# Reordered per-tile schedule on the Pool, sync and Vector queues of the GroupNorm, patch top-k and scatter kernel

A Trainium2 kernel in raw Bass, reviewed for correctness before it was run.

## The reference

~~~python
import numpy as np
import jax
import jax.numpy as jnp
def _softmax(x, axis=-1):
    return jax.nn.softmax(x, axis=axis)
def _gelu(x):
    return jax.nn.gelu(x, approximate=True)
def _silu(x):
    return jax.nn.silu(x)
def _sigmoid(x):
    return jax.nn.sigmoid(x)
def _layernorm(x, axis=-1, eps=1e-5):
    m = jnp.mean(x, axis=axis, keepdims=True)
    v = jnp.var(x, axis=axis, keepdims=True)
    return (x - m) / jnp.sqrt(v + eps)
def _scatter_add(tgt, idx, src, axis=0):
    return tgt.at[idx].add(src)
def _segment_sum(src, seg, n):
    return jax.ops.segment_sum(src, seg, n)
kernel_name = 'mk_conv_preact_d1_conv_nchw256_e681e6'
def setup_inputs(seed: int = 0):
    np.random.seed(seed)
    _w = jnp.asarray
    def _rec_inputs():
        import jax
        import jax.numpy as jnp
        _gk = jax.random.key(seed)
        x = 1.508e-05 + 1 * jax.random.normal(jax.random.fold_in(_gk, 1), (4, 256, 256, 256), jnp.float32)
        return x
    x = _rec_inputs()
    def _L0_conv_setup():
        import jax, jax.numpy as jnp
        import numpy as np
        N = 4
        C = 256
        H = 256
        W = 256
        P = 32
        W_GRAD = 0.5
        W_ACT = 0.5
        PROP = 0.5
        def _grad_mag(x):
            n, c, h, w = x.shape
            xf = x.reshape(n * c, 1, h, w)
            gx = jnp.array([[[[-1.0, 0.0, 1.0]]]], dtype=x.dtype)
            gy = jnp.array([[[[-1.0], [0.0], [1.0]]]], dtype=x.dtype)
            dn = ('NCHW', 'OIHW', 'NCHW')
            ex = jax.lax.conv_general_dilated(xf, gx, (1, 1), ((0, 0), (1, 1)), dimension_numbers=dn)
            ey = jax.lax.conv_general_dilated(xf, gy, (1, 1), ((1, 1), (0, 0)), dimension_numbers=dn)
            return (jnp.abs(ex) + jnp.abs(ey)).reshape(n, c, h, w)
        key = jax.random.key(seed)
        x = jax.random.normal(key, (N, C, H, W), dtype=jnp.float32)
        return {'x': x}
    _L0_conv_all = _L0_conv_setup()
    _L0_conv_in = {k: v for k, v in _L0_conv_all.items() if k in ()}
    del _L0_conv_all
    return {
        "x": x,
    }
def reference(x):
    import jax
    import jax.numpy as jnp
    def _L0_conv_ref(x):
        import jax, jax.numpy as jnp
        import numpy as np
        N = 4
        C = 256
        H = 256
        W = 256
        P = 32
        W_GRAD = 0.5
        W_ACT = 0.5
        PROP = 0.5
        def _grad_mag(x):
            n, c, h, w = x.shape
            xf = x.reshape(n * c, 1, h, w)
            gx = jnp.array([[[[-1.0, 0.0, 1.0]]]], dtype=x.dtype)
            gy = jnp.array([[[[-1.0], [0.0], [1.0]]]], dtype=x.dtype)
            dn = ('NCHW', 'OIHW', 'NCHW')
            ex = jax.lax.conv_general_dilated(xf, gx, (1, 1), ((0, 0), (1, 1)), dimension_numbers=dn)
            ey = jax.lax.conv_general_dilated(xf, gy, (1, 1), ((1, 1), (0, 0)), dimension_numbers=dn)
            return (jnp.abs(ex) + jnp.abs(ey)).reshape(n, c, h, w)
        n = x.shape[0]
        nh, nw = (H // P, W // P)
        num_patches = nh * nw
        k = max(1, int(PROP * C))
        s = W_GRAD * _grad_mag(x) + W_ACT * jnp.abs(x)
        sp = s.reshape(n, C, nh, P, nw, P).mean(axis=(3, 5))
        sp = sp.reshape(n, C, num_patches)
        order = jnp.argsort(-sp, axis=1)
        ranks = jnp.argsort(order, axis=1)
        mask = (ranks < k).astype(x.dtype)
        mask_sp = mask.reshape(n, C, nh, nw)[:, :, :, None, :, None]
        out = (x.reshape(n, C, nh, P, nw, P) * mask_sp).reshape(n, C, H, W)
        return out
    def _gn(v, G=32, eps=1e-5):
        B_, C_, H_, W_ = v.shape
        g = v.reshape(B_, G, C_ // G, H_, W_)
        m = jnp.mean(g, axis=(2, 3, 4), keepdims=True)
        s = jnp.var(g, axis=(2, 3, 4), keepdims=True)
        return ((g - m) / jnp.sqrt(s + eps)).reshape(v.shape)
    def _ln_c(v, eps=1e-6):
        m = jnp.mean(v, axis=1, keepdims=True)
        s = jnp.var(v, axis=1, keepdims=True)
        return (v - m) / jnp.sqrt(s + eps)
    def _ln_t(v, eps=1e-5):
        m = jnp.mean(v, axis=-1, keepdims=True)
        s = jnp.var(v, axis=-1, keepdims=True)
        return (v - m) / jnp.sqrt(s + eps)
    def _to_tokens(v):
        B_, C_, H_, W_ = v.shape
        return v.reshape(B_, C_, H_ * W_).transpose(0, 2, 1)
    def _from_tokens(t, like):
        B_, C_, H_, W_ = like.shape
        return t.transpose(0, 2, 1).reshape(B_, C_, H_, W_)
    x = x + _L0_conv_ref(_gn(x))
    return x
_drawn_inputs = setup_inputs
def setup_inputs(seed=0):
    import zlib
    import numpy as np
    out = dict(_drawn_inputs(seed))
    spreads = {}
    factors = {}
    for name, (base, spread) in spreads.items():
        noise = np.random.default_rng([zlib.crc32(name.encode()), seed]).standard_normal(out[name].shape)
        drawn = base * np.exp(spread * noise) if base else spread * noise
        out[name] = jnp.asarray(drawn.astype(out[name].dtype))
    for name, factor in factors.items():
        out[name] = (out[name] * factor).astype(out[name].dtype)
    return out
~~~

## The kernel before

This version passed the check below.

~~~python
import concourse.bass as bass
from concourse import mybir
from contextlib import ExitStack
FP32 = mybir.dt.float32
BF16 = mybir.dt.bfloat16
INT32 = mybir.dt.int32
UINT32 = mybir.dt.uint32
ALU = mybir.AluOpType
ACT = mybir.ActivationFunctionType
AX = mybir.AxisListType
IMAGES, CHANNELS, HEIGHT, WIDTH = 4, 256, 256, 256
GROUPS = 32
PATCH = 32
KEPT = CHANNELS // 2
EPS = 1e-5
PARTS = 128
BANDS = HEIGHT // PATCH
COLS = WIDTH // PATCH
TILE_CH = PARTS // BANDS
TILES = CHANNELS // TILE_CH
AREA = PATCH * PATCH
PIX = COLS * AREA
HALF = PIX // 2
HALF_COLS = COLS // 2
GROUP_PARTS = CHANNELS // GROUPS * BANDS
PATCHES = BANDS * COLS
ALL_TILES = IMAGES * TILES
LAST = TILES - 1
RING = 4
BN = 512
CHUNKS = PIX // BN
INSIDE = (PATCH - 2) * PATCH
FIRST_STEP = (CHANNELS - KEPT) // TILE_CH
STEPS = TILES - FIRST_STEP
DENSE_FROM = 12
COPIES = (2, 1, 1, 1, 1, 1, 1, 1, 1, 1, 1, 0, 0, 0, 0, 0)
COPIED_TILES = sum(COPIES) // 2
assert sum(COPIES) % 2 == 0 and COPIED_TILES <= FIRST_STEP
BLOCK = 4
SETS = 3
COLUMNS = STEPS * BANDS
BLOCKS = COLUMNS // BLOCK
STEP_BLOCKS = BANDS // BLOCK
ALL_BLOCKS = IMAGES * BLOCKS
LAG = FIRST_STEP + 2
PE_DOWN = 5
PE_SUMS = PE_DOWN + 1
POOL_DOWN = COLS - PE_DOWN
PLACES = 2
ACROSS = COLS - 1
MISSING = 2 * IMAGES * TILES * PARTS * COLS
ROWS = IMAGES * TILES * PARTS * COLS
LARGER, ENDS, MEANS, ACROSS_LAST, DOWN, CENTRED, ROWS_AT_EDGE, COLUMNS_AT_EDGE = range(8)
KINDS = 8
ORDER = "o0 a0 o1 v0 o2 a1 o3 p0 a2 v1 a3 a4 v2 a5 p1 a6 v3 a7 v4 p2 v5".split()
ORDER_DENSE = ("o0 a0 o1 v0 o2 a1 o3 p0 a2 v1 a3 d0 d1 v2 d2 d3 a4 p1 d4 a5 v3 d5 d6 a6 d7 v4 a7 p2 v5"
               .split())
def dense(tile):
    return tile % TILES >= DENSE_FROM
def dense_until(tile):
    return sum(dense(t) for t in range(tile + 1))
def steps_until(tile):
    return tile // TILES * STEPS + max(0, tile % TILES - FIRST_STEP + 1)
def copied_tile(tile):
    return 0 <= tile - (IMAGES - 1) * TILES < COPIED_TILES
def loads_until(tile):
    return tile // RING + (tile % RING != 0)
def stores_until(tile):
    return sum(0 if copied_tile(t) else 2 if dense(t) else 1 for t in range(tile % RING, tile + 1, RING))
def step_of_block(n):
    return n // BLOCKS * TILES + FIRST_STEP + n % BLOCKS // STEP_BLOCKS
def groupnorm_patch_topk(nc: bass.Bass, x: bass.AP, out: bass.AP):
    ctx = ExitStack()
    with ctx:
        def sb(name, shape, dt=FP32):
            return ctx.enter_context(nc.sbuf_tensor(name, shape, dt))
        def pb(name, shape, dt=FP32):
            return ctx.enter_context(nc.psum_tensor(name, shape, dt))
        def sem(name):
            return ctx.enter_context(nc.semaphore(name))
        ring = [sb(f"ring{b}", [PARTS, PIX]) for b in range(RING)]
        slots = [sb(f"slots{s}", [PARTS, BLOCK * AREA]) for s in range(SETS)]
        place = [sb(f"place{b}", [PARTS, INSIDE]) for b in range(PLACES)]
        edges = sb("edges", [PARTS, COLS, 2, PATCH])
        ends = sb("ends", [PARTS, COLS, PATCH, 2])
        thrown = sb("thrown", [PARTS, AREA], BF16)
        larger = [sb(f"larger{b}", [PARTS, INSIDE], BF16) for b in range(3)]
        plus = sb("plus", [PARTS, PARTS])
        minus = sb("minus", [PARTS, PARTS])
        from_above = sb("from_above", [PARTS, PARTS])
        from_below = sb("from_below", [PARTS, PARTS])
        at_top = sb("at_top", [PARTS, PARTS])
        at_bottom = sb("at_bottom", [PARTS, PARTS])
        averager = sb("averager", [PARTS, PARTS])
        same_channel = sb("same_channel", [PARTS, TILE_CH])
        same_band = sb("same_band", [PARTS, BANDS])
        same_band16 = sb("same_band16", [PARTS, BANDS], BF16)
        minus_half = sb("minus_half", [PARTS, 1])
        place_numbers = sb("place_numbers", [PATCHES, 1], INT32)
        first_row = sb("first_row", [PATCHES, 1])
        group_numbers = sb("group_numbers", [PARTS, 2, TILES], INT32)
        stats = sb("stats", [PARTS, CHUNKS, 6])
        record = [sb(f"record{b}", [PARTS, 3]) for b in range(RING)]
        all_sums = sb("sums", [PARTS, RING, KINDS, COLS])
        sums = [all_sums[:, b] for b in range(RING)]
        totals = sb("totals", [PARTS, COLS])
        spread = sb("spread", [PARTS, 1])
        away = sb("away", [PARTS, 1])
        var = sb("var", [PARTS, 1])
        rstd = sb("rstd", [PARTS, 1])
        newton = sb("newton", [PARTS, 1])
        correction = sb("correction", [PARTS, 1])
        scale = sb("scale", [PARTS, RING])
        factors = sb("factors", [PARTS, 2, 2, TILES])
        by_band = sb("by_band", [PARTS, BANDS, COLS])
        left = sb("left", [PATCHES, CHANNELS])
        largest = sb("largest", [PATCHES, 2, 8])
        picked = sb("picked", [PATCHES, TILE_CH], UINT32)
        picked_row = sb("picked_row", [PATCHES, TILE_CH])
        missing = sb("missing", [PATCHES, TILE_CH])
        picked_at = sb("picked_at", [PATCHES, COLS, TILE_CH])
        chosen = sb("chosen", [PATCHES, TILE_CH, BANDS], BF16)
        rows = sb("rows", [PARTS, COLUMNS], UINT32)
        group = sb("group", [PARTS, BANDS], UINT32)
        one_hot = sb("one_hot", [PARTS, BANDS, 2, TILES])
        selected = sb("selected", [PARTS, BANDS, 2, TILES])
        factor = sb("factor", [PARTS, COLUMNS])
        offset = sb("offset", [PARTS, COLUMNS])
        masked = sb("masked", [PARTS, COLS])
        coef = sb("coef", [PARTS, 2, 2, COLS])
        vertical = [pb(f"vertical{b}", [PARTS, AREA]) for b in range(3)]
        border_bank = pb("border_bank", [PARTS, 2 * WIDTH])
        rank_bank = pb("rank_bank", [PARTS, 512])
        score_bank = rank_bank[0:PATCHES, 0:TILE_CH]
        mask_bank = rank_bank[:, 16:16 + COLS]
        var_bank = rank_bank[:, 24:25]
        mean_bank = rank_bank[:, 25:26]
        picked_bank = rank_bank[:, 32:32 + BANDS]
        table_bank = rank_bank[:, 64:64 + 2 * GROUPS].rearrange("p (h k t) -> p h k t", h=2, k=2)
        constants = sem("constants")
        slots_cleared = sem("slots_cleared")
        first_loaded = [sem(f"first_loaded{k}") for k in range(4)]
        loaded = [sem(f"loaded{b}") for b in range(RING)]
        stored = [sem(f"stored{b}") for b in range(RING)]
        copied = sem("copied")
        stats_ready = sem("stats_ready")
        mean_ready = sem("mean_ready")
        minus_mean_ready = sem("minus_mean_ready")
        border_ready = sem("border_ready")
        border_free = sem("border_free")
        place_ready = sem("place_ready")
        place_free = sem("place_free")
        ends_ready = sem("ends_ready")
        ends_free = sem("ends_free")
        edges_ready = sem("edges_ready")
        edges_free = sem("edges_free")
        vertical_ready = sem("vertical_ready")
        vertical_free = sem("vertical_free")
        centred = sem("centred")
        recorded = sem("recorded")
        spread_ready = sem("spread_ready")
        var_ready = sem("var_ready")
        stable_var_ready = sem("stable_var_ready")
        scale_ready = sem("scale_ready")
        scale_step = sem("scale_step")
        by_band_ready = sem("by_band_ready")
        scores_moved = sem("scores_moved")
        order_ready = sem("order_ready")
        turned = sem("turned")
        rows_ready = sem("rows_ready")
        factors_ready = sem("factors_ready")
        coef_ready = sem("coef_ready")
        dense_finished = sem("dense_finished")
        gathered = [sem(f"gathered{s}") for s in range(SETS)]
        finished = sem("finished")
        scattered = [sem(f"scattered{s}") for s in range(SETS)]
        block = ctx.enter_context(nc.Block())
        CONSTANTS = 25
        x_rows = x.rearrange("t p (w f) -> (t p w) f", w=COLS)
        out_rows = out.rearrange("t p (w f) -> (t p w) f", w=COLS)
        def by_patch(buffer):
            return buffer[:].rearrange("p (w r c) -> p w r c", w=COLS, r=PATCH)
        def patch(buffer, w):
            return buffer[:, w * AREA:(w + 1) * AREA]
        def wait_loaded(engine, tile):
            if tile == 0:
                for part in first_loaded:
                    engine.wait_ge(part, 16)
            else:
                engine.wait_ge(loaded[tile % RING], 16 * loads_until(tile))
        def wait_summed(engine, tile):
            engine.wait_ge(vertical_free, PE_SUMS * (tile + 1))
        def slot(n, j):
            return slots[n % SETS][:, j * AREA:(j + 1) * AREA]
        def column(n, j):
            return n % BLOCKS * BLOCK + j
        def blocks_before(n):
            return n // SETS
        @block.gpsimd
        def _(pool):
            steps = [0]
            def make(ins):
                steps[0] += 1
                ins.then_inc(constants, 1)
                pool.wait_ge(constants, steps[0])
            def diagonal(columns, count, step, base, value):
                make(nc.gpsimd.affine_select(out=columns, in_=columns, compare_op=ALU.not_equal, fill=value,
                                             base=base, pattern=[[-step, count]], channel_multiplier=1))
            def bands(m, band):
                return m[:].rearrange("p (c b) -> p c b", b=BANDS)[:, :, band]
            make(nc.gpsimd.memset(minus_half[:], -0.5))
            make(nc.gpsimd.memset(all_sums[:], 0.0))
            make(nc.gpsimd.memset(factors[:], 0.0))
            make(nc.gpsimd.memset(same_channel[:], 1.0))
            make(nc.gpsimd.memset(averager[:], 0.0))
            make(nc.gpsimd.memset(plus[:], 0.0))
            for m in (minus, from_above, from_below, at_top, at_bottom):
                make(nc.gpsimd.memset(m[:], 0.0))
            for first in range(0, PARTS, GROUP_PARTS):
                make(nc.gpsimd.memset(averager[first:first + GROUP_PARTS, first:first + GROUP_PARTS],
                                      1.0 / GROUP_PARTS))
            diagonal(plus[:], PARTS, 1, 0, 1.0)
            diagonal(minus[:], PARTS, 1, 0, -1.0)
            diagonal(bands(at_top, 0), TILE_CH, BANDS, 0, 1.0)
            diagonal(bands(at_bottom, BANDS - 1), TILE_CH, BANDS, 1 - BANDS, 1.0)
            diagonal(from_above[:], PARTS, 1, 1, -1.0)
            diagonal(from_below[:], PARTS, 1, -1, -1.0)
            make(nc.gpsimd.memset(bands(from_above, 0), 0.0))
            make(nc.gpsimd.memset(bands(from_below, BANDS - 1), 0.0))
            make(nc.gpsimd.affine_select(out=same_channel[:], in_=same_channel[:], compare_op=ALU.is_ge, fill=0.0,
                                         base=0, pattern=[[-BANDS, TILE_CH]], channel_multiplier=1))
            make(nc.gpsimd.affine_select(out=same_channel[:], in_=same_channel[:], compare_op=ALU.is_ge, fill=0.0,
                                         base=BANDS - 1, pattern=[[BANDS, TILE_CH]], channel_multiplier=-1))
            make(nc.gpsimd.iota(place_numbers[:], pattern=[[0, 1]], base=0, channel_multiplier=1))
            make(nc.gpsimd.iota(group_numbers[:], pattern=[[1, 2], [2, TILES]], base=0, channel_multiplier=0))
            assert steps[0] == CONSTANTS, steps[0]
            def difference(tile, k):
                m = POOL_DOWN * tile + k
                if m >= PLACES:
                    pool.wait_ge(place_free, m - PLACES + 1)
                v = patch(ring[tile % RING], PE_DOWN + k)
                nc.gpsimd.tensor_tensor(place[m % PLACES][:], v[:, 2 * PATCH:], v[:, 0:INSIDE], ALU.subtract)\
                    .then_inc(place_ready, 1)
            def end_columns(tile):
                xs = by_patch(ring[tile % RING])
                if tile:
                    pool.wait_ge(ends_free, tile)
                nc.gpsimd.tensor_tensor(ends[:, 0:ACROSS], xs[:, 0:ACROSS, :, 0:2], xs[:, 0:ACROSS, :, PATCH - 2:],
                                        ALU.add).then_inc(ends_ready, 1)
            def columns_at_edge(tile):
                xs = by_patch(ring[tile % RING])
                nm = record[tile % RING][:, 2:3]
                between = edges[:].rearrange("p w k r -> p (w k r)")[:, PATCH:(2 * COLS - 1) * PATCH]
                if tile:
                    pool.wait_ge(edges_free, tile)
                nc.gpsimd.tensor_tensor(between.rearrange("p (w k r) -> p w r k", k=2, r=PATCH),
                                        xs[:, 1:, :, 0:2], xs[:, 0:COLS - 1, :, PATCH - 2:], ALU.subtract)
                nc.gpsimd.tensor_tensor(edges[:, 0, 0, :], xs[:, 0, :, 1], nm.broadcast_to([PARTS, PATCH]), ALU.add)
                nc.gpsimd.tensor_tensor(edges[:, COLS - 1, 1, :], xs[:, COLS - 1, :, PATCH - 2],
                                        nm.broadcast_to([PARTS, PATCH]), ALU.add).then_inc(edges_ready, 1)
            def gather_block(n):
                pool.wait_ge(rows_ready, steps_until(step_of_block(n)))
                if n >= SETS:
                    pool.wait_ge(scattered[n % SETS], 16 * BLOCK * blocks_before(n))
                for j in range(BLOCK):
                    row = rows[:, column(n, j):column(n, j) + 1]
                    nc.gpsimd.indirect_dma_start(slot(n, j), None, x_rows,
                                                 bass.IndirectOffsetOnAxis(ap=row, axis=0), bounds_check=ROWS - 1,
                                                 oob_is_err=False).then_inc(gathered[n % SETS], 16)
            def scatter_block(n):
                image, last = n // BLOCKS, step_of_block(n)
                if n % STEP_BLOCKS == 0:
                    stored_first = [t for t in range(last + 1) if t < last or not dense(t)]
                    for b in range(RING):
                        pool.wait_ge(stored[b], 16 * stores_until([t for t in stored_first if t % RING == b][-1]))
                    if n == BLOCKS * (IMAGES - 1):
                        pool.wait_ge(copied, 16 * sum(COPIES))
                pool.wait_ge(finished, n + 1)
                for j in range(BLOCK):
                    row = rows[:, column(n, j):column(n, j) + 1]
                    nc.gpsimd.indirect_dma_start(out_rows, bass.IndirectOffsetOnAxis(ap=row, axis=0),
                                                 slot(n, j), None, bounds_check=ROWS - 1,
                                                 oob_is_err=False).then_inc(scattered[n % SETS], 16)
            scale_steps = [0]
            def then(ins):
                scale_steps[0] += 1
                ins.then_inc(scale_step, 1)
                pool.wait_ge(scale_step, scale_steps[0])
            def partition_spread(tile):
                part_mean, part_var, nm = (record[tile % RING][:, k:k + 1] for k in range(3))
                pool.wait_ge(minus_mean_ready, tile + 1)
                then(nc.gpsimd.tensor_tensor(away[:], part_mean, nm, ALU.add))
                then(nc.gpsimd.tensor_tensor(newton[:], away[:], away[:], ALU.mult))
                nc.gpsimd.tensor_tensor(spread[:], newton[:], part_var, ALU.add).then_inc(spread_ready, 1)
            def scales(tile):
                nm = record[tile % RING][:, 2:3]
                now = scale[:, tile % RING:tile % RING + 1]
                made = factors[:, tile // TILES % 2, :, tile % TILES:tile % TILES + 1]
                pool.wait_ge(stable_var_ready, tile + 1)
                then(nc.gpsimd.tensor_tensor(rstd[:], var[:], minus_half[:], ALU.pow))
                then(nc.gpsimd.tensor_tensor(newton[:], rstd[:], rstd[:], ALU.mult))
                then(nc.gpsimd.tensor_tensor(correction[:], newton[:], var[:], ALU.mult))
                then(nc.gpsimd.tensor_scalar(newton[:], correction[:], -0.5, 1.5, ALU.mult, ALU.add))
                then(nc.gpsimd.tensor_tensor(now, rstd[:], newton[:], ALU.mult))
                nc.gpsimd.tensor_scalar(made[:, 0], now, 1.0, 1.0, ALU.mult, ALU.add)
                nc.gpsimd.tensor_tensor(made[:, 1], now, nm, ALU.mult).then_inc(scale_ready, 1)
            for tile in range(ALL_TILES):
                n = tile - LAG
                wait_loaded(pool, tile)
                partition_spread(tile)
                difference(tile, 0)
                if n >= 2:
                    scatter_block(n - 2)
                if n >= 0:
                    gather_block(n)
                scales(tile)
                end_columns(tile)
                difference(tile, 1)
                columns_at_edge(tile)
                difference(tile, 2)
                if tile == 1:
                    for s in range(SETS):
                        nc.gpsimd.memset(slots[s][:], 0.0).then_inc(slots_cleared, 1)
                    pool.wait_ge(slots_cleared, SETS)
            scatter_block(ALL_TILES - LAG - 2)
            for n in range(ALL_TILES - LAG, ALL_BLOCKS):
                gather_block(n)
                scatter_block(n - 1)
            scatter_block(ALL_BLOCKS - 1)
        @block.sync
        def _(sp):
            def load_tile(tile):
                b = tile % RING
                if tile >= RING:
                    before = tile - RING
                    sp.wait_ge(place_ready, POOL_DOWN * (before + 1))
                    sp.wait_ge(edges_free, before + 1)
                    wait_summed(sp, before)
                    sp.wait_ge(stored[b], 16 * stores_until(before))
                sp.dma_start(ring[b][:], x[tile]).then_inc(loaded[b], 16)
            def store_tile(tile):
                wait_loaded(sp, tile)
                sp.dma_start(out[tile], ring[tile % RING][:]).then_inc(stored[tile % RING], 16)
            def store_finished(tile):
                for h in range(2):
                    sp.wait_ge(dense_finished, 2 * (dense_until(tile) - 1) + h + 1)
                    sp.dma_start(out[tile, :, h * HALF:(h + 1) * HALF],
                                 ring[tile % RING][:, h * HALF:(h + 1) * HALF]).then_inc(stored[tile % RING], 16)
            copies = [(TILES * (IMAGES - 1) + h // 2, h % 2) for h in range(sum(COPIES))]
            def copy_half():
                tile, h = copies.pop(0)
                pixels = slice(h * HALF, (h + 1) * HALF)
                sp.dma_start(out[tile, :, pixels], x[tile, :, pixels]).then_inc(copied, 16)
            for quarter, signal in enumerate(first_loaded):
                part = slice(quarter * PIX // 4, (quarter + 1) * PIX // 4)
                sp.dma_start(ring[0][:, part], x[0, :, part]).then_inc(signal, 16)
            for tile in range(1, RING):
                load_tile(tile)
            for tile in range(ALL_TILES):
                if not (dense(tile) or copied_tile(tile)):
                    store_tile(tile)
                if tile < TILES:
                    for _ in range(COPIES[tile]):
                        copy_half()
                if tile and dense(tile - 1):
                    store_finished(tile - 1)
                if RING <= tile + RING - 1 < ALL_TILES:
                    load_tile(tile + RING - 1)
            store_finished(ALL_TILES - 1)
            for b in range(RING):
                sp.wait_ge(stored[b], 16 * stores_until(ALL_TILES - RING + b))
            for s in range(SETS):
                sp.wait_ge(scattered[s], 16 * BLOCK * len(range(s, ALL_BLOCKS, SETS)))
            sp.wait_ge(copied, 16 * sum(COPIES))
        @block.tensor
        def _(pe):
            def mean(tile):
                pe.wait_ge(stats_ready, tile + 1)
                nc.tensor.matmul(mean_bank, averager[:], record[tile % RING][:, 0:1], start=True, stop=True)\
                    .then_inc(mean_ready, 1)
            def variance(tile):
                pe.wait_ge(spread_ready, tile + 1)
                nc.tensor.matmul(var_bank, averager[:], spread[:], start=True, stop=True).then_inc(var_ready, 1)
            def rows_at_edge(tile):
                xs = by_patch(ring[tile % RING])
                beyond = record[tile % RING][:, 2:3].broadcast_to([PARTS, WIDTH])
                top, bottom = border_bank[:, 0:WIDTH], border_bank[:, WIDTH:]
                if tile:
                    pe.wait_ge(border_free, tile)
                nc.tensor.matmul(border_bank[:], plus[:],
                                 xs.rearrange("p w r c -> p r w c")[:, 1:PATCH - 1:PATCH - 3],
                                 start=True, stop=False)
                nc.tensor.matmul(top, from_above[:], xs[:, :, PATCH - 1, :], start=False, stop=False)
                nc.tensor.matmul(bottom, from_below[:], xs[:, :, 0, :], start=False, stop=False)
                nc.tensor.matmul(top, at_top[:], beyond, start=False, stop=False)
                nc.tensor.matmul(bottom, at_bottom[:], beyond, start=False, stop=True).then_inc(border_ready, 1)
            def inner(tile, k):
                m = PE_SUMS * tile + k
                v = vertical[m % 3]
                if m >= 3:
                    pe.wait_ge(vertical_free, m - 2)
                for h in range(2):
                    if k < PE_DOWN:
                        xs = patch(ring[tile % RING], k)
                        first, end = ((0, AREA // 2), (AREA // 2, INSIDE))[h]
                        to, a, b = v[:, first:end], xs[:, first + 2 * PATCH:end + 2 * PATCH], xs[:, first:end]
                    else:
                        xs = by_patch(ring[tile % RING])[:, ACROSS, h * PATCH // 2:(h + 1) * PATCH // 2]
                        to = v[:, h * AREA // 2:h * AREA // 2 + INSIDE // 2]
                        a, b = xs[:, :, 2:], xs[:, :, 0:PATCH - 2]
                    nc.tensor.matmul(to, plus[:], a, start=True, stop=False)
                    done = nc.tensor.matmul(to, minus[:], b, start=False, stop=True)
                done.then_inc(vertical_ready, 1)
            def move_scores(tile):
                pe.wait_ge(by_band_ready, tile + 1)
                nc.tensor.matmul(score_bank, by_band[:].rearrange("p b w -> p (b w)"), same_channel[:],
                                 start=True, stop=True).then_inc(scores_moved, 1)
            def turn_order(tile):
                pe.wait_ge(order_ready, steps_until(tile))
                if dense(tile):
                    nc.tensor.matmul(mask_bank, chosen[:].rearrange("p c b -> p (c b)"), same_band16[0:PATCHES, :],
                                     start=True, stop=True)
                nc.tensor.matmul(picked_bank, picked_at[:].rearrange("p w k -> p (w k)"),
                                 same_channel[0:PATCHES, 0:BANDS], start=True, stop=True)
                for h in range(2):
                    first = h * GROUP_PARTS
                    last = nc.tensor.matmul(table_bank[:, h, :, 0:tile % TILES + 1],
                                            plus[:, first:first + 1].broadcast_to([PARTS, PARTS]),
                                            factors[:, tile // TILES % 2, :, 0:tile % TILES + 1],
                                            start=True, stop=True)
                last.then_inc(turned, 1)
            def turn_if_step(tile):
                if tile >= 0 and tile % TILES >= FIRST_STEP:
                    turn_order(tile)
            pe.wait_ge(constants, CONSTANTS)
            mean(0)
            for tile in range(ALL_TILES):
                wait_loaded(pe, tile)
                variance(tile)
                inner(tile, 0)
                if tile:
                    move_scores(tile - 1)
                inner(tile, 1)
                turn_if_step(tile - 1)
                inner(tile, 2)
                rows_at_edge(tile)
                inner(tile, 3)
                inner(tile, 4)
                if tile + 1 < ALL_TILES:
                    mean(tile + 1)
                inner(tile, 5)
            move_scores(ALL_TILES - 1)
            turn_if_step(ALL_TILES - 1)
        @block.scalar
        def _(act):
            def finish_place(n, j):
                q = column(n, j)
                if j == 0:
                    act.wait_ge(gathered[n % SETS], 16 * BLOCK * (blocks_before(n) + 1))
                    act.wait_ge(factors_ready, steps_until(step_of_block(n)))
                done = nc.scalar.activation(slot(n, j), slot(n, j), ACT.Identity, scale=factor[:, q:q + 1],
                                            bias=offset[:, q:q + 1])
                if j == BLOCK - 1:
                    done.then_inc(finished, 1)
            def finish_dense(tile, w):
                if w == 0:
                    act.wait_ge(coef_ready, dense_until(tile))
                v = patch(ring[tile % RING], w)
                made = coef[:, tile % 2]
                done = nc.scalar.activation(v, v, ACT.Identity, scale=made[:, 0, w:w + 1], bias=made[:, 1, w:w + 1])
                if w % HALF_COLS == HALF_COLS - 1:
                    done.then_inc(dense_finished, 1)
            def sums_of(tile, steps):
                r = tile % RING
                n = tile - LAG - 1
                buffer = ring[r]
                assert steps[-1] == f"v{PE_SUMS - 1}"
                if tile >= RING:
                    act.wait_ge(recorded, tile - RING + 1)
                for one in steps:
                    kind, k = one[0], int(one[1:])
                    if kind == "p":
                        m = POOL_DOWN * tile + k
                        w = PE_DOWN + k
                        act.wait_ge(place_ready, m + 1)
                        v = place[m % PLACES][:]
                        nc.scalar.activation(v, v, ACT.Abs, accum_out=sums[r][:, DOWN, w:w + 1])\
                            .then_inc(place_free, 1)
                    elif kind == "v":
                        m = PE_SUMS * tile + k
                        act.wait_ge(vertical_ready, m + 1)
                        if k < PE_DOWN:
                            v, to = vertical[m % 3][:, 0:INSIDE], sums[r][:, DOWN, k:k + 1]
                        else:
                            v = vertical[m % 3][:].rearrange("p (h f) -> p h f", h=2)[:, :, 0:INSIDE // 2]
                            to = sums[r][:, ACROSS_LAST, ACROSS:COLS]
                        nc.scalar.activation(v, v, ACT.Abs, accum_out=to).then_inc(vertical_free, 1)
                    elif kind == "a":
                        if k == 0:
                            act.wait_ge(minus_mean_ready, tile + 1)
                        if tile or k:
                            act.wait_ge(centred, COLS * tile + k)
                        nc.scalar.activation(thrown[:], patch(buffer, k), ACT.Abs, bias=record[r][:, 2:3],
                                             accum_out=sums[r][:, CENTRED, k:k + 1]).then_inc(centred, 1)
                    elif kind == "o":
                        if n >= 0:
                            finish_place(n, k)
                    else:
                        finish_dense(tile - 1, k)
            act.wait_ge(constants, CONSTANTS)
            for tile in range(ALL_TILES):
                sums_of(tile, ORDER_DENSE if tile and dense(tile - 1) else ORDER)
            for j in range(BLOCK):
                finish_place(ALL_TILES - LAG - 1, j)
            for w in range(COLS):
                finish_dense(ALL_TILES - 1, w)
            for n in range(ALL_TILES - LAG, ALL_BLOCKS):
                for j in range(BLOCK):
                    finish_place(n, j)
        @block.vector
        def _(dve):
            def settle():
                dve.drain()
            def statistics(tile, part):
                if tile >= ALL_TILES:
                    return
                buffer, r = ring[tile % RING], tile % RING
                if tile == 0:
                    dve.wait_ge(first_loaded[part], 16)
                elif part == 0:
                    wait_loaded(dve, tile)
                for k in range(part * CHUNKS // 4, (part + 1) * CHUNKS // 4):
                    nc.vector.bn_stats(stats[:, k, :], buffer[:, k * BN:(k + 1) * BN])
                if part == 3:
                    settle()
                    nc.vector.bn_aggr(record[r][:, 0:2], stats[:]).then_inc(stats_ready, 1)
                    nc.vector.tensor_reduce(sums[r][:, MEANS, 0:ACROSS],
                                            stats[:].rearrange("p (w k) (e s) -> p w k e s", k=2, e=2)
                                            [:, 0:ACROSS, :, :, 1], AX.XY, ALU.add)
            def minus_mean(tile):
                if tile < ALL_TILES:
                    dve.wait_ge(mean_ready, tile + 1)
                    nc.vector.tensor_scalar(record[tile % RING][:, 2:3], mean_bank, -1.0, None, ALU.mult)\
                        .then_inc(minus_mean_ready, 1)
            def inner_across(tile, patches):
                xs = by_patch(ring[tile % RING])
                settle()
                for w in patches:
                    nc.vector.scalar_tensor_tensor(out=larger[w % 3][:].rearrange("p (r c) -> p r c", r=PATCH),
                                                   in0=xs[:, w, :, 2:], scalar=0.0, in1=xs[:, w, :, 0:PATCH - 2],
                                                   op0=ALU.add, op1=ALU.max,
                                                   accum_out=sums[tile % RING][:, LARGER, w:w + 1])
            def end_columns(tile):
                dve.wait_ge(ends_ready, tile + 1)
                nc.vector.tensor_reduce(sums[tile % RING][:, ENDS, 0:ACROSS], ends[:, 0:ACROSS], AX.XY, ALU.add)\
                    .then_inc(ends_free, 1)
            def columns_at_edge(tile):
                dve.wait_ge(edges_ready, tile + 1)
                nc.vector.tensor_reduce(sums[tile % RING][:, COLUMNS_AT_EDGE, :], edges[:], AX.XY, ALU.add,
                                        apply_absolute_value=True).then_inc(edges_free, 1)
            def rows_at_edge(tile):
                dve.wait_ge(border_ready, tile + 1)
                nc.vector.tensor_reduce(sums[tile % RING][:, ROWS_AT_EDGE, :],
                                        border_bank[:].rearrange("p (a w c) -> p w a c", a=2, w=COLS), AX.XY, ALU.add,
                                        apply_absolute_value=True).then_inc(border_free, 1)
            def stable_variance(tile):
                dve.wait_ge(var_ready, tile + 1)
                if tile:
                    dve.wait_ge(scale_ready, tile)
                nc.vector.tensor_scalar(var[:], var_bank, EPS, None, ALU.add).then_inc(stable_var_ready, 1)
            def weigh(tile, kind, weight):
                these = sums[tile % RING][:, kind, 0:ACROSS]
                nc.vector.tensor_scalar(these, these, weight, None, ALU.mult)
            def total(tile):
                wait_summed(dve, tile)
                nc.vector.tensor_reduce(totals[:], sums[tile % RING].rearrange("p k w -> p w k"), AX.X, ALU.add)\
                    .then_inc(recorded, 1)
            def score(tile):
                r = tile % RING
                settle()
                dve.wait_ge(scale_ready, tile + 1)
                nc.vector.scalar_tensor_tensor(out=by_band[:],
                                               in0=totals[:].unsqueeze(1).broadcast_to([PARTS, BANDS, COLS]),
                                               scalar=scale[:, r:r + 1],
                                               in1=same_band[:].unsqueeze(2).broadcast_to([PARTS, BANDS, COLS]),
                                               op0=ALU.mult, op1=ALU.mult).then_inc(by_band_ready, 1)
            def keep_scores(tile):
                t = tile % TILES
                dve.wait_ge(scores_moved, tile + 1)
                nc.vector.tensor_scalar(left[:, t * TILE_CH:(t + 1) * TILE_CH], score_bank, 0.0, None, ALU.max)
            def pick(tile):
                image, t = tile // TILES, tile % TILES
                seen = left[:, 0:(t + 1) * TILE_CH]
                for k in range(2):
                    settle()
                    nc.vector.max(largest[:, k], seen)
                    settle()
                    nc.vector.max_index(picked[:, 8 * k:8 * k + 8], largest[:, k], seen)
                    nc.vector.match_replace(out=seen, in_to_replace=largest[:, k], in_values=seen, imm_value=-1.0)
                settle()
                nc.vector.tensor_scalar(picked_row[:], picked[:], float(PATCHES), first_row[:, 0:1], ALU.mult, ALU.add)
                if dense(tile):
                    nc.vector.tensor_scalar(missing[:], picked[:], float(t * TILE_CH), float(MISSING),
                                            ALU.is_ge, ALU.mult)
                    nc.vector.scalar_tensor_tensor(out=chosen[:],
                                                   in0=left[:, t * TILE_CH:(t + 1) * TILE_CH].unsqueeze(2)
                                                   .broadcast_to([PATCHES, TILE_CH, BANDS]),
                                                   scalar=0.0,
                                                   in1=same_channel[0:PATCHES, 0:BANDS].unsqueeze(1)
                                                   .broadcast_to([PATCHES, TILE_CH, BANDS]),
                                                   op0=ALU.is_lt, op1=ALU.mult)
                    settle()
                    nc.vector.tensor_tensor(picked_row[:], picked_row[:], missing[:], ALU.add)
                settle()
                nc.vector.tensor_tensor(picked_at[:],
                                        picked_row[:].unsqueeze(1).broadcast_to([PATCHES, COLS, TILE_CH]),
                                        same_band[0:PATCHES].unsqueeze(2).broadcast_to([PATCHES, COLS, TILE_CH]),
                                        ALU.mult).then_inc(order_ready, 1)
                if t == LAST and image + 1 < IMAGES:
                    nc.vector.tensor_scalar(first_row[:], first_row[:], float(CHANNELS * PATCHES), None, ALU.add)
            def choices(tile):
                image, t = tile // TILES, tile % TILES
                s = t - FIRST_STEP
                columns = slice(s * BANDS, (s + 1) * BANDS)
                dve.wait_ge(turned, steps_until(tile))
                if dense(tile):
                    made = coef[:, tile % 2]
                    shift = factors[:, image % 2, 1, t:t + 1]
                    if dense_until(tile) > 2:
                        dve.wait_ge(dense_finished, 2 * (dense_until(tile) - 2))
                    nc.vector.tensor_scalar(made[:, 0], mask_bank, scale[:, tile % RING:tile % RING + 1], 1.0,
                                            ALU.mult, ALU.add)
                    nc.vector.tensor_scalar(made[:, 1], mask_bank, shift, None, ALU.mult).then_inc(coef_ready, 1)
                last = (image - 1) * BLOCKS + (s + 1) * STEP_BLOCKS - 1
                if last >= 0:
                    for b in range(max(0, last - SETS + 1), last + 1):
                        dve.wait_ge(scattered[b % SETS], 16 * BLOCK * (blocks_before(b) + 1))
                nc.vector.tensor_copy(rows[:, columns], picked_bank).then_inc(rows_ready, 1)
                settle()
                nc.vector.tensor_scalar(group[:], rows[:, columns], 9, GROUPS - 1, ALU.logical_shift_right,
                                        ALU.bitwise_and)
                settle()
                shape = [PARTS, BANDS, 2, t + 1]
                nc.vector.tensor_tensor(one_hot[:, :, :, 0:t + 1],
                                        group[:].unsqueeze(2).unsqueeze(3).broadcast_to(shape),
                                        group_numbers[:, :, 0:t + 1].unsqueeze(1).broadcast_to(shape), ALU.is_equal)
                for kind, made in enumerate((factor, offset)):
                    settle()
                    nc.vector.tensor_tensor(selected[:, :, :, 0:t + 1], one_hot[:, :, :, 0:t + 1],
                                            table_bank[:, :, kind, 0:t + 1].unsqueeze(1).broadcast_to(shape), ALU.mult)
                    settle()
                    done = nc.vector.tensor_reduce(made[:, columns], selected[:, :, :, 0:t + 1], AX.XY, ALU.add)
                done.then_inc(factors_ready, 1)
            def step(tile):
                now, prev = tile < ALL_TILES, tile - 1
                ranked = prev >= 0 and prev % TILES >= FIRST_STEP
                if now:
                    inner_across(tile, (0, 1))
                else:
                    settle()
                if prev >= 0:
                    total(prev)
                if now:
                    stable_variance(tile)
                if prev >= 0:
                    score(prev)
                statistics(tile + 1, 0)
                if prev >= 0:
                    keep_scores(prev)
                if ranked:
                    pick(prev)
                statistics(tile + 1, 1)
                if ranked:
                    choices(prev)
                if now:
                    inner_across(tile, (2, 3, 4))
                    statistics(tile + 1, 2)
                    end_columns(tile)
                    statistics(tile + 1, 3)
                    inner_across(tile, (5, 6))
                    rows_at_edge(tile)
                    if tile + 1 < ALL_TILES:
                        weigh(tile + 1, MEANS, -2.0 * (BN // 2))
                    minus_mean(tile + 1)
                    columns_at_edge(tile)
                    settle()
                    weigh(tile, LARGER, 2.0)
            for part in range(3):
                statistics(0, part)
            dve.wait_ge(constants, CONSTANTS)
            statistics(0, 3)
            settle()
            weigh(0, MEANS, -2.0 * (BN // 2))
            minus_mean(0)
            nc.vector.tensor_reduce(same_band[:], plus[:].rearrange("p (c b) -> p b c", b=BANDS), AX.X, ALU.add)
            nc.vector.tensor_copy(first_row[:], place_numbers[:])
            settle()
            nc.vector.tensor_copy(same_band16[:], same_band[:])
            for tile in range(ALL_TILES + 1):
                step(tile)
def kernel(**inputs):
    import numpy as _np
    import concourse.bacc as _bacc
    from concourse import mybir as _mybir
    from concourse.bass_utils import run_bass_kernel_spmd as _run
    nc = _bacc.Bacc("TRN2", target_bir_lowering=False, num_devices=1)
    a = inputs["x"]
    shape = a.shape
    split = (IMAGES, CHANNELS, BANDS, PATCH, COLS, PATCH)
    a = _np.ascontiguousarray(_np.asarray(a).reshape(split).transpose(0, 1, 2, 4, 3, 5))\
        .reshape(IMAGES * TILES, PARTS, PIX)
    x = nc.dram_tensor("in_x_dram", a.shape, _mybir.dt.from_np(a.dtype), kind="ExternalInput").ap()
    out = nc.dram_tensor("out_0_dram", a.shape, _mybir.dt.from_np(a.dtype), kind="ExternalOutput").ap()
    groupnorm_patch_topk(nc, x, out)
    r = _run(nc, [{"in_x_dram": a}], core_ids=[0])
    y = r.results[0]["out_0_dram"].reshape(IMAGES, CHANNELS, BANDS, COLS, PATCH, PATCH)
    return y.transpose(0, 1, 2, 4, 3, 5).reshape(shape)
~~~

## The change

The change keeps every instruction and reshapes the order in which three queues issue them. Pool scatters finished blocks first, hands over the end columns and the scale before it waits for gather rows, and makes its last two differences back to back. The sync queue writes plain tiles out two iterations earlier, so that ring slots are released sooner. The Vector engine moves its across-column maxima into the gaps where it would wait for ACT, PE or Pool, and weighs the means at the end of the step.

~~~diff
--- before.py
+++ after.py
@@ -307,18 +307,18 @@
             for tile in range(ALL_TILES):
                 n = tile - LAG
                 wait_loaded(pool, tile)
                 partition_spread(tile)
-                difference(tile, 0)
                 if n >= 2:
                     scatter_block(n - 2)
+                difference(tile, 0)
+                end_columns(tile)
+                scales(tile)
                 if n >= 0:
                     gather_block(n)
-                scales(tile)
-                end_columns(tile)
                 difference(tile, 1)
+                difference(tile, 2)
                 columns_at_edge(tile)
-                difference(tile, 2)
                 if tile == 1:
                     for s in range(SETS):
                         nc.gpsimd.memset(slots[s][:], 0.0).then_inc(slots_cleared, 1)
                     pool.wait_ge(slots_cleared, SETS)
@@ -350,16 +350,20 @@
             def copy_half():
                 tile, h = copies.pop(0)
                 pixels = slice(h * HALF, (h + 1) * HALF)
                 sp.dma_start(out[tile, :, pixels], x[tile, :, pixels]).then_inc(copied, 16)
+            def store_early(tile):
+                if tile < ALL_TILES and not (dense(tile) or copied_tile(tile)):
+                    store_tile(tile)
             for quarter, signal in enumerate(first_loaded):
                 part = slice(quarter * PIX // 4, (quarter + 1) * PIX // 4)
                 sp.dma_start(ring[0][:, part], x[0, :, part]).then_inc(signal, 16)
             for tile in range(1, RING):
                 load_tile(tile)
+            for tile in range(RING - 2):
+                store_early(tile)
             for tile in range(ALL_TILES):
-                if not (dense(tile) or copied_tile(tile)):
-                    store_tile(tile)
+                store_early(tile + RING - 2)
                 if tile < TILES:
                     for _ in range(COPIES[tile]):
                         copy_half()
                 if tile and dense(tile - 1):
@@ -655,8 +659,9 @@
                 now, prev = tile < ALL_TILES, tile - 1
                 ranked = prev >= 0 and prev % TILES >= FIRST_STEP
                 if now:
                     inner_across(tile, (0, 1))
+                    inner_across(tile, (2, 3))
                 else:
                     settle()
                 if prev >= 0:
                     total(prev)
@@ -669,23 +674,23 @@
                     keep_scores(prev)
                 if ranked:
                     pick(prev)
                 statistics(tile + 1, 1)
+                if now:
+                    inner_across(tile, (4, 5, 6))
                 if ranked:
                     choices(prev)
                 if now:
-                    inner_across(tile, (2, 3, 4))
                     statistics(tile + 1, 2)
                     end_columns(tile)
                     statistics(tile + 1, 3)
-                    inner_across(tile, (5, 6))
                     rows_at_edge(tile)
-                    if tile + 1 < ALL_TILES:
-                        weigh(tile + 1, MEANS, -2.0 * (BN // 2))
                     minus_mean(tile + 1)
                     columns_at_edge(tile)
                     settle()
                     weigh(tile, LARGER, 2.0)
+                    if tile + 1 < ALL_TILES:
+                        weigh(tile + 1, MEANS, -2.0 * (BN // 2))
             for part in range(3):
                 statistics(0, part)
             dve.wait_ge(constants, CONSTANTS)
             statistics(0, 3)
~~~

## The check

The check is the build for the chip, then a run in the instruction-level simulator with its race detector on. The run must end, and the outputs must be finite and agree with the reference within bounds. The ways it can end:

A. it passes
B. a data race: two accesses to the same memory (SBUF, PSUM or DRAM) that nothing orders, a PSUM bank conflict among them
C. a semaphore race: a wait that different increments can meet, or an increment or clear that is not ordered with a wait and can change what the wait sees
D. deadlock or hang: instructions wait on each other for ever, whether the build finds the cycle, the simulator stops, or the run times out
E. NaN or inf turns up in an output or on the way
F. wrong values: finite, but they differ from the reference by more than the check allows
G. a read of memory that was never written or still holds another tile's data, or an access out of bounds
H. the build refuses the kernel: no space, an operand or instruction that the hardware rules do not allow, or a check of the builder such as low-precision accumulation
I. the chip stops the program with an error

## The review, before the run

**Ring buffers and early stores.** This has the widest reach.
- At iteration `tile`, `store_early(tile + RING - 2)` stores tile+2. Its load was issued at iteration tile−1 by `load_tile(tile + RING - 1)`, or in the prologue for tiles 2 and 3. `wait_loaded(sp, tile)` therefore waits only for a DMA already issued.
- Tiles 0 and 1 are stored before the loop, so each plain tile is stored exactly once. Dense and copied tiles are still skipped, so `stores_until` stays right.
- The next store on the same `stored[b]` is tile t+4. Its load waits for `16 * stores_until(before)`, so two tiles never share that count in flight.
- Only dense tiles are changed in place, and those still leave through `store_finished`.

**Release of a ring slot.** `load_tile` waits for `place_ready`, `edges_free`, `wait_summed` and `stored`.
- Pool's `columns_at_edge` now follows `difference(tile, 2)`, so `place_ready` no longer covers it.
- `edges_free` does: its third op raises `edges_ready`, and DVE reduces `edges` before `edges_free`.
- `end_columns` precedes the later differences on Pool. All `inner_across` calls precede DVE's `columns_at_edge`.
- ACT's in-place `finish_dense` is ordered by `coef_ready`, one DVE step after `columns_at_edge` of that tile.

**Place buffers.** There are two buffers and three differences per tile.
- Difference 2 (m = 3t+2) waits `place_free >= 3t+1`, which is ACT's `p0` of the same tile.
- Before `p0`, ACT needs `a0`, `a1`, `v0` and block t−11. None of these needs Pool's `columns_at_edge(t)`, so moving that call behind the wait closes no cycle.
- In `ORDER_DENSE`, `p0` also precedes `d0`.

**Pool waits, with LAG = 10.**
- `scatter_block(n - 2)` at tile T handles block T−12. ACT finishes it at `o3` of `sums_of(T-1)`, and it was gathered in Pool iteration T−2. Its last ranked tile is at most T−4.
- `gather_block(n)` needs at the tightest `choices(T-2)`, in DVE step T−1. `scales(T)` ahead of it waits for `stable_variance(T)` in step T, which is already later.
- `end_columns(T)` before `scales(T)` waits only for DVE step T−1.
- `gather_block` still waits for the scatter of block n−3, issued one iteration earlier. `newton`, `var` and `rstd` keep their `then` waits.

**Vector scratch and drains.** `larger[w % 3]` is written as 0,1 | 2,0 | 1,2,0. Each `inner_across` begins with `settle()`, so every rewrite is separated by a drain.
- `weigh(tile + 1, MEANS, ...)` lost the drain inside the former `inner_across(5, 6)`, but the final `settle()` now stands between the reduction and it.
- The weighted values are read by `total` only after the next step's drains.
- `choices` is now followed directly by `bn_stats` into `stats`, disjoint from `factor`, `offset` and `selected`. Part 3 drains before `bn_aggr`.
- The extra step at `ALL_TILES` has no tile; the moved call is guarded by `if now`.

**PSUM.** `rank_bank` is shared by six results. The skill's PSUM page says accesses by different engines to one bank and quadrant must be kept apart even at different columns.
- PE order is variance, scores, turn, mean. The scores wait for `by_band_ready`, after the variance read.
- The turn waits for `order_ready`, after `keep_scores`. The mean waits for `stats_ready`, raised after `choices`, which still precedes statistics part 3.
- The next variance waits, through `spread_ready`, for `minus_mean`. Border and vertical banks are untouched.

**DRAM.** Earlier stores only widen the gap before a scatter to the same rows. The scatter waits on `stored` and `copied` are unchanged. Rewriting `rows` still waits for old scatters: at s = 7 the scatter is issued in Pool iteration 16i+11 and the rewrite is in step 16i+16.

**Numerics and build.** Operands, shapes, allocations and weights are the same; no sum is formed in a new order.

**Least trust:** Pool's `columns_at_edge` behind difference 2, where slot release now rests on `edges_free` alone. It holds.

A 0.89, B 0.04, C 0.01, D 0.03, E 0.003, F 0.015, G 0.005, H 0.005, I 0.002.
Forecast: A.

## The result

The version passed the check. It also gave the right result on a Trainium2 chip.

## An earlier try

An earlier version of this change failed with a data race:

~~~text
RaceCondition: Single-core race (core 0)
READ(sums) without proper synchronization with prior op WRITE(sums) which is DVE instruction #50, but this READ is only synchronized with DVE instructions through #48.
Prior Instruction I-10294 : DVE TensorReduce out=[dt.float32@sums_set+80:[[256, 128], [1, 7]]] in=[dt.float32@stats_set+1:[[96, 128], [12, 7], [6, 2], [3, 2]]] op=AluOpType.add axis=AxisListType.XY 
Current Instruction I-10297 : DVE TensorScalarPtr out=[dt.float32@sums_set+80:[[256, 128], [1, 7]]] in=[dt.float32@sums_set+80:[[256, 128], [1, 7]], -512] op0=AluOpType.mult reverse0=False op1=AluOpType.bypass reverse1=False apply_transpose=False is_tensor_scalar_addr=False is_scalar_tensor_tensor=False is_tensor_tensor_scan=False negate_second_output=False 
~~~

From that version to this one:

~~~diff
--- before.py
+++ after.py
@@ -684,11 +684,12 @@
                     end_columns(tile)
                     statistics(tile + 1, 3)
                     rows_at_edge(tile)
+                    minus_mean(tile + 1)
+                    columns_at_edge(tile)
+                    settle()
+                    weigh(tile, LARGER, 2.0)
                     if tile + 1 < ALL_TILES:
                         weigh(tile + 1, MEANS, -2.0 * (BN // 2))
-                    minus_mean(tile + 1)
-                    columns_at_edge(tile)
-                    weigh(tile, LARGER, 2.0)
             for part in range(3):
                 statistics(0, part)
             dve.wait_ge(constants, CONSTANTS)
~~~

## Which parts matter

Each of these was run through the same check:

- the change without its part at lines 311 to 320 (from `difference(tile, 0)`) of the kernel before: passed the check
- the change without its part at lines 359 to 659 (from `for tile in range(ALL_TILES):`) of the kernel before: gave wrong values ("output 0 (4, 256, 256, 256): relative error 1.706e-01 (under 2e-2 is asked for); farthest at (3, 62, 16, 93): -5.4199676513671875 for -10.836856842041016")

## Why

**The weighing of the means (Vector).** `statistics(tile + 1, 3)` ends with a `tensor_reduce` into `sums[r][:, MEANS, 0:ACROSS]`, and `weigh(tile + 1, MEANS, ...)` reads the same seven columns back. In the kernel before, the `settle()` that opens `inner_across(tile, (5, 6))` stood between them. Moving that call took the drain away.

The earlier try shows what follows. It kept `weigh(tile + 1, MEANS, ...)` right after `rows_at_edge(tile)` and had no closing `settle()`. The checker named exactly this pair. Offset 80 is 64 for ring 1 plus 16 for `MEANS`, and -512 is `-2.0 * (BN // 2)`.

The instruction number fits a count without drains:
- The prologue issues 23 Vector instructions.
- In `step(0)`, the first four maxima and `stable_variance` reach 28, and two statistics parts reach 36.
- Three more maxima reach 39, part 2 reaches 43, and `end_columns` is 44.
- The `bn_stats` of part 3 are 45 to 48, `bn_aggr` is 49, and the reduce is 50.

"Synchronized ... through #48" is therefore the drain before `bn_aggr`, and the tile is 1. The order now is reduce, `rows_at_edge`, `minus_mean`, `columns_at_edge`, `settle()`, then both weighings. That closes it, and the run passed.

**Coverage of the maxima (Vector).** The calls are now `(0, 1)`, `(2, 3)` and `(4, 5, 6)`, so each of the seven patches is summed once per tile. The run without the part at lines 359 to 659 shows what a gap can do. By line numbers, that part holds the early stores and the inserted `inner_across(tile, (2, 3))`.

With `(2, 3)` gone and `(2, 3, 4)` already replaced, `LARGER` for w = 2 and 3 keeps its memset zero. Scores there are too small by uneven amounts, and the ranking changes. The farthest element is in column 93, and 93 // 32 = 2. Its value is about half the expected one, as for a patch left at x instead of scaled.

**Scratch.** `larger[w % 3]` is written in the order 0, 1 | 2, 0 | 1, 2, 0, with a `settle()` before each call.

**Early stores (sync).** At iteration `tile`, the store of tile+2 waits for a load issued at iteration tile−1 or in the prologue. An offset of `RING - 1` would break this. At iteration 1, `store_early(4)` would come first and wait for `loaded[0]` at 16, while `load_tile(4)` stands later in the same queue and is the first load to raise that count. The queue would wait for itself (not run). Slot reuse stays ordered by `sp.wait_ge(stored[b], 16 * stores_until(before))`.

**Pool order.** `columns_at_edge` now follows the last difference, so `place_ready` no longer implies that its ring reads are over. `sp.wait_ge(edges_free, before + 1)` does. The change without the Pool part also passed, so the other parts do not depend on the new Pool order.

**Not settled.** No run removes the early stores alone, since the run that takes them out also takes out `(2, 3)`. No run removes only the closing `settle()` from the final order. No timing is shown.

## On a chip

This version also gave the right result on a Trainium2 chip, so what stays open is whether other runs with other engine timings agree; the race detector's clean run bears on that, but no second chip run is shown. No chip run of the earlier try is shown. The Trainium skill's page "VectorE: DVE Perf Modes" reports stale same-engine reads without a semaphore, but also that one intervening Vector op removed them; in that try the `rows_at_edge` reduce stood between, so its behaviour there cannot be told from the code.

## The review in hindsight

The forecast was right, and the deciding step was this: `weigh(tile + 1, MEANS, ...)` "lost the drain inside the former `inner_across(5, 6)`, but the final `settle()` now stands between the reduction and it." The earlier try failed on exactly that pair without the drain.

Two points were weaker. The review gave the least trust to "Pool's `columns_at_edge` behind difference 2", and what it said there held: the change passes with or without the Pool part. The place where a slip did produce a race was the means weighing, which got two sentences.

The review also never said outright that the three `inner_across` calls cover patches 0 to 6 once each. The list "0,1 | 2,0 | 1,2,0" fits it but was used only for scratch reuse. The run with a part left out, which lost a patch pair and the early stores, ended in finite wrong values, and no race report is shown for it.

## What to carry to other kernels

When a call that begins with a drain is moved, list every pair of Vector instructions that its drain used to separate and that touch the same bytes, at least one of them writing, including pairs that have nothing to do with the call, and find the new drain or wait for each. A Vector instruction that reads what an earlier Vector instruction wrote needs such an ordering even though both sit in one queue. When a loop over parts is split and spread over a step, add up the indices again, because a part left out may raise no race and show up just as wrong values.
